# Start-up work rebalanced: last-skip weights, three-part adjacency and bias split on ScalarE and VectorE instead of GpSimd, with extra TensorE filler matmuls in the first group

A Trainium2 kernel in raw Bass, reviewed for correctness before it was run.

## The reference

~~~python
import numpy as np
import jax
import jax.numpy as jnp
def _softmax(x, axis=-1):
    return jax.nn.softmax(x, axis=axis)
def _gelu(x):
    return jax.nn.gelu(x, approximate=True)
def _silu(x):
    return jax.nn.silu(x)
def _sigmoid(x):
    return jax.nn.sigmoid(x)
def _layernorm(x, axis=-1, eps=1e-05):
    m = jnp.mean(x, axis=axis, keepdims=True)
    v = jnp.var(x, axis=axis, keepdims=True)
    return (x - m) / jnp.sqrt(v + eps)
def _scatter_add(tgt, idx, src, axis=0):
    return tgt.at[idx].add(src)
def _segment_sum(src, seg, n):
    return jax.ops.segment_sum(src, seg, n)
kernel_name = 'mk_adj_preln_d2_adj_r2_b007f1'
def setup_inputs(seed: int=0):
    np.random.seed(seed)
    _w = jnp.asarray
    def _rec_inputs():
        import jax
        import jax.numpy as jnp
        _gk = jax.random.key(seed)
        x = -0.000125 + 0.9999 * jax.random.normal(jax.random.fold_in(_gk, 1), (64, 128, 128), jnp.float32)
        _w = (1.0 + jnp.arange(128, dtype=jnp.float32)) ** (-0.5)
        _w = _w / _w.mean()
        _pij = jnp.clip(0.125 * _w[:, None] * _w[None, :], 0.0, 1.0)
        _a = jax.random.uniform(jax.random.fold_in(_gk, 2), (128, 128)) < _pij
        _a = jnp.logical_or(_a, jnp.swapaxes(_a, -1, -2))
        _a = jnp.logical_or(_a, jnp.eye(128, dtype=bool))
        _af = _a.astype(jnp.float32)
        _af = _af * jax.random.uniform(jax.random.fold_in(_gk, 3), (128, 128), jnp.float32, 0.05, 0.000488281)
        adj = _af
        return (x, adj)
    x, adj = _rec_inputs()
    def _L0_gnn_setup():
        import jax, jax.numpy as jnp
        import numpy as np
        B, T, D, H = (64, 1024, 128, 128)
        MAX_SKIP = 4
        def _lstm_last(Wih, Whh, bih, bhh, xs):
            N, _, Hd = xs.shape
            bias = bih + bhh
            def step(carry, x_t):
                h, c = carry
                g = x_t @ Wih.T + h @ Whh.T + bias
                i, f, gg, o = jnp.split(g, 4, axis=-1)
                c = jax.nn.sigmoid(f) * c + jax.nn.sigmoid(i) * jnp.tanh(gg)
                h = jax.nn.sigmoid(o) * jnp.tanh(c)
                return ((h, c), None)
            init = (jnp.zeros((N, Hd), xs.dtype), jnp.zeros((N, Hd), xs.dtype))
            (h_last, _), _ = jax.lax.scan(step, init, jnp.swapaxes(xs, 0, 1))
            return h_last
        key = jax.random.key(seed)
        ks = jax.random.split(key, 8)
        s = 0.05
        x = jax.random.normal(ks[0], (B, T, D), jnp.float32)
        adj = jax.random.uniform(ks[1], (T, T), jnp.float32) / T
        Wg0 = jax.random.normal(ks[2], (D, H), jnp.float32) * s
        bg0 = jnp.zeros((H,), jnp.float32)
        Wg1 = jax.random.normal(ks[3], (H, H), jnp.float32) * s
        bg1 = jnp.zeros((H,), jnp.float32)
        Wih = jax.random.normal(ks[4], (MAX_SKIP, 4 * H, H), jnp.float32) * s
        Whh = jax.random.normal(ks[5], (MAX_SKIP, 4 * H, H), jnp.float32) * s
        bih = jax.random.normal(ks[6], (MAX_SKIP, 4 * H), jnp.float32) * s
        bhh = jax.random.normal(ks[7], (MAX_SKIP, 4 * H), jnp.float32) * s
        return dict(x=x, adj=adj, Wg0=Wg0, bg0=bg0, Wg1=Wg1, bg1=bg1, Wih=Wih, Whh=Whh, bih=bih, bhh=bhh)
    _L0_gnn_all = _L0_gnn_setup()
    _L0_gnn_in = {k: v for k, v in _L0_gnn_all.items() if k in ('Wg0', 'bg0', 'Wg1', 'bg1', 'Wih', 'Whh', 'bih', 'bhh')}
    del _L0_gnn_all
    def _L1_gnn_setup():
        import jax, jax.numpy as jnp
        import numpy as np
        B, J, F_IN, F_OUT = (8192, 17, 128, 128)
        key = jax.random.key(seed)
        k1, k2, k3, k4 = jax.random.split(key, 4)
        gain = 1.414
        bound = gain * np.sqrt(6.0 / (F_IN + F_OUT))
        W = jax.random.uniform(k2, (3, F_IN, F_OUT), dtype=jnp.float32, minval=-bound, maxval=bound)
        stdv = 1.0 / np.sqrt(F_OUT)
        bias = jax.random.uniform(k4, (F_OUT,), dtype=jnp.float32, minval=-stdv, maxval=stdv)
        return {'x': jax.random.normal(k1, (B, J, F_IN), dtype=jnp.float32), 'W': W, 'adj': jax.random.uniform(k3, (J, J), dtype=jnp.float32), 'bias': bias}
    _L1_gnn_all = _L1_gnn_setup()
    _L1_gnn_in = {k: v for k, v in _L1_gnn_all.items() if k in ('W', 'bias')}
    del _L1_gnn_all
    return {'x': x, 'adj': adj, 'L0_gnn_Wg0': _L0_gnn_in['Wg0'], 'L0_gnn_bg0': _L0_gnn_in['bg0'], 'L0_gnn_Wg1': _L0_gnn_in['Wg1'], 'L0_gnn_bg1': _L0_gnn_in['bg1'], 'L0_gnn_Wih': _L0_gnn_in['Wih'], 'L0_gnn_Whh': _L0_gnn_in['Whh'], 'L0_gnn_bih': _L0_gnn_in['bih'], 'L0_gnn_bhh': _L0_gnn_in['bhh'], 'L1_gnn_W': _L1_gnn_in['W'], 'L1_gnn_bias': _L1_gnn_in['bias']}
def reference(x, adj, L0_gnn_Wg0, L0_gnn_bg0, L0_gnn_Wg1, L0_gnn_bg1, L0_gnn_Wih, L0_gnn_Whh, L0_gnn_bih, L0_gnn_bhh, L1_gnn_W, L1_gnn_bias):
    import jax
    import jax.numpy as jnp
    def _L0_gnn_ref(x, adj, Wg0, bg0, Wg1, bg1, Wih, Whh, bih, bhh):
        import jax, jax.numpy as jnp
        import numpy as np
        B, T, D, H = (64, 1024, 128, 128)
        MAX_SKIP = 4
        def _lstm_last(Wih, Whh, bih, bhh, xs):
            N, _, Hd = xs.shape
            bias = bih + bhh
            def step(carry, x_t):
                h, c = carry
                g = x_t @ Wih.T + h @ Whh.T + bias
                i, f, gg, o = jnp.split(g, 4, axis=-1)
                c = jax.nn.sigmoid(f) * c + jax.nn.sigmoid(i) * jnp.tanh(gg)
                h = jax.nn.sigmoid(o) * jnp.tanh(c)
                return ((h, c), None)
            init = (jnp.zeros((N, Hd), xs.dtype), jnp.zeros((N, Hd), xs.dtype))
            (h_last, _), _ = jax.lax.scan(step, init, jnp.swapaxes(xs, 0, 1))
            return h_last
        h = jax.nn.relu(jnp.einsum('ts,bsh->bth', adj, x @ Wg0 + bg0))
        h = jax.nn.relu(jnp.einsum('ts,bsh->bth', adj, h @ Wg1 + bg1))
        Bv, Tv, Hd = h.shape
        for p in range(1, MAX_SKIP + 1):
            nw = Tv // p
            wins = h[:, :nw * p, :].reshape(Bv * nw, p, Hd)
            last = _lstm_last(Wih[p - 1], Whh[p - 1], bih[p - 1], bhh[p - 1], wins)
            idx = jnp.arange(nw) * p + (p - 1)
            h = h.at[:, idx, :].set(last.reshape(Bv, nw, Hd))
        return h
    def _L1_gnn_ref(x, W, adj, bias):
        import jax, jax.numpy as jnp
        import numpy as np
        B, J, F_IN, F_OUT = (8192, 17, 128, 128)
        adj_0 = jnp.diag(jnp.diagonal(adj))
        adj_1 = jnp.triu(adj, k=1)
        adj_2 = jnp.tril(adj, k=-1)
        h = jnp.einsum('bjf,kfo->kbjo', x, W)
        out = jnp.einsum('ij,bjo->bio', adj_0, h[0]) + jnp.einsum('ij,bjo->bio', adj_1, h[1]) + jnp.einsum('ij,bjo->bio', adj_2, h[2])
        return out + bias[None, None, :]
    h = jnp.maximum(_layernorm(x, axis=-1), 0.0)
    x = x + _L0_gnn_ref(h, adj, L0_gnn_Wg0, L0_gnn_bg0, L0_gnn_Wg1, L0_gnn_bg1, L0_gnn_Wih, L0_gnn_Whh, L0_gnn_bih, L0_gnn_bhh)
    h = jnp.maximum(_layernorm(x, axis=-1), 0.0)
    x = x + _L1_gnn_ref(h, L1_gnn_W, adj, L1_gnn_bias)
    return x
_drawn_inputs = setup_inputs
def setup_inputs(seed=0):
    import zlib
    import numpy as np
    out = dict(_drawn_inputs(seed))
    spreads = {'L0_gnn_bg0': (0.0, 0.8), 'L0_gnn_bg1': (0.0, 0.8)}
    factors = {'L0_gnn_Wg0': 6.16,
     'L0_gnn_Wg1': 3.951,
     'L0_gnn_Wih': 2.943,
     'L0_gnn_Whh': 8.0,
     'L0_gnn_bih': 3.232,
     'L0_gnn_bhh': 3.281}
    for name, (base, spread) in spreads.items():
        noise = np.random.default_rng([zlib.crc32(name.encode()), seed]).standard_normal(out[name].shape)
        drawn = base * np.exp(spread * noise) if base else spread * noise
        out[name] = jnp.asarray(drawn.astype(out[name].dtype))
    for name, factor in factors.items():
        out[name] = (out[name] * factor).astype(out[name].dtype)
    return out
~~~

## The kernel before

This version passed the check below.

Parts that the change does not touch are left out, as marked.

~~~python
from collections import namedtuple
from contextlib import ExitStack
import concourse.bass as bass
from concourse import mybir
F32 = mybir.dt.float32
F32R = mybir.dt.float32r
ALU = mybir.AluOpType
ACT = mybir.ActivationFunctionType
B, T, D = 64, 128, 128
G = 16
GROUPS = B // G
HB = G // 2
STREAMS = 2
PACK = 512 // T
QUARTERS = 4
HBANKS = HB // PACK
EPS = 1e-5
ADJ_PARTS = 3
I, F, C, O = range(4)
FIRST_STEP = (I, C, O)
LATER_STEP = (I, C, F, O)
F_READ = LATER_STEP.index(F) + 1
SKIPS = (1, 2, 3, 4)
def lstm_units():
    units = []
    for p in SKIPS:
        chunks = max(1, (T // p) * HB // 512)
        nw = (T // p) // chunks
        for c in range(chunks):
            for j in range(p):
                for s in range(STREAMS):
                    units.append((p, s, j, c * nw, nw, FIRST_STEP if j == 0 else LATER_STEP))
    return units
UNITS = lstm_units()
GATES_BEFORE = [sum(len(u[5]) for u in UNITS[:k]) for k in range(len(UNITS) + 1)]
GATES = GATES_BEFORE[-1]
def ends_last_skip(k):
    p, s, j = UNITS[k][:3]
    return p == SKIPS[-1] and j == p - 1
STEPS_OF = [2 if u[5] == FIRST_STEP else 3 if ends_last_skip(k) else 4 for k, u in enumerate(UNITS)]
STEPS_BEFORE = [sum(STEPS_OF[:k]) for k in range(len(UNITS) + 1)]
STEPS = STEPS_BEFORE[-1]
def last_unit(k, s):
    return next((n for n in range(k - 1, -1, -1) if UNITS[n][1] == s), None)
LAST_OF = [last_unit(len(UNITS), s) for s in range(STREAMS)]
LOWS = len(UNITS) - STREAMS
WARM = 16
ADJP, OUTP = "adj", "out"
Plan = namedtuple("Plan", [
    "at",
    "after_f",
    "chunks",
    "read_after",
    "read_ahead",
    "out_before",
])
def both(n):
    return (ADJP, n), (OUTP, n - 1)
START = {(1, 1): ((ADJP, 0),), (2, 0): both(1), (2, 1): both(2), (2, 2): both(3),
         (3, 0): both(4), (3, 1): both(5), (3, 2): both(6)}
STEADY = Plan(
    at={**START, (4, 0): both(7), (4, 1): both(8), (4, 2): both(9), (5, 0): both(10), (5, 1): ((OUTP, 10),),
        (7, 4): ((ADJP, 11),), (9, 0): both(12), (10, 1): ((OUTP, 12),),
        (13, 4): ((ADJP, 13),), (15, 0): both(14), (15, 2): both(15), (16, 1): ((OUTP, 15),)},
    after_f=(11, 13), chunks=((0, 3), (3, 3), (6, 3), (9, 2), (11, 2), (13, 3)),
    read_after={2: 0, 3: 1, 4: 2, 5: 3}, read_ahead={10: 4, 16: 5}, out_before={7: 4, 11: 5, 17: 6})
LATE = Plan(
    at={**START, (4, 0): ((OUTP, 6),), (7, 4): ((ADJP, 7),), (9, 0): both(8), (10, 1): ((OUTP, 8),),
        (13, 4): ((ADJP, 9),), (15, 0): both(10), (15, 2): both(11), (16, 1): ((OUTP, 11),)},
    after_f=(7, 9), chunks=((0, 3), (3, 3), (6, 1), (7, 2), (9, 3), (12, 4)),
    read_after={2: 0, 3: 1, 4: 2}, read_ahead={10: 3, 16: 4}, out_before={7: 3, 11: 4, 17: 5})
CHUNKS = len(STEADY.chunks)
TAIL = range(LATE.chunks[-1][0], G)
NORM_AT, SPLIT_AT = 0, 2
CELL_EARLY = (1, 2, 15)
def chunk_of(plan, n):
    c = next(c for c, (first, size) in enumerate(plan.chunks) if first <= n < first + size)
    return c, n == plan.chunks[c][0], n == sum(plan.chunks[c]) - 1
LN_STATS_AT = {4 + k: range(3 * k, min(3 * k + 3, G)) for k in range(6)}
LN_COMBINE_AT = 10
LN_APPLY_AT = {12 + k: (2 * k, 2 * k + 1) for k in range(G // 2)}
LN_RELU_AT = {15: 0, 19: 1}
def program(nc, x_tbd, adj_t, wg0, bg0_col, wg1, bg1, wih_t, whh_t, bih_t, bhh_t, w_l1, bias, out_tbd):
    with ExitStack() as ctx:
        def sb(name, shape, dt=F32):
            return ctx.enter_context(nc.sbuf_tensor(name, shape, dt))
        def sem(name):
            return ctx.enter_context(nc.semaphore(name))
        X = sb("X", [T, B, D])
# ... lines 90 to 93 left out
        U = sb("U", [128, STREAMS, HB * T])
        Z = sb("Z", [128, STREAMS, HB * T])
        Y = sb("Y", [T, STREAMS, HB * D])
        UK = sb("UK", [128, 4, ADJ_PARTS * T])
        HH = sb("HH", [128, STREAMS, T, HB], F32R)
        HL = sb("HL", [128, STREAMS, T, HB], F32R)
        HF = sb("HF", [128, STREAMS, HB // 2, T, 2])
        SH = sb("SH", [128, STREAMS, 512], F32R)
        SL = sb("SL", [128, STREAMS, 512], F32R)
        GT = sb("GT", [128, STREAMS, 4, 512])
        CS = sb("CS", [128, STREAMS, 512])
        IC = sb("IC", [128, STREAMS, 512])
        TC = sb("TC", [128, STREAMS, 512])
        HT = sb("HT", [128, STREAMS, 512])
        WI = sb("WI", [D, 4, 4 * D])
        WH = sb("WH", [D, 3, 4 * D])
        WIH = sb("WIH", [D, 4, 4 * D], F32R)
        WIL = sb("WIL", [D, 4, 4 * D], F32R)
        WHH = sb("WHH", [D, 3, 4 * D], F32R)
        WHL = sb("WHL", [D, 3, 4 * D], F32R)
        ADJ = sb("ADJ", [T, T])
# ... lines 115 to 123 left out
        BIAS = sb("BIAS", [T, D])
        BIASH = sb("BIASH", [T, D], F32R)
        BIAS2 = sb("BIAS2", [T, D], F32R)
        TWO = sb("TWO", [T, T], F32R)
        BI = sb("BI", [D, 16])
        BH = sb("BH", [D, 16])
        BG = sb("BG", [D, 16])
        ONES = sb("ONES", [T, D])
        IDENT = sb("IDENT", [128, 128])
# ... lines 133 to 140 left out
        LN = sb("LN", [T, 5, G])
        VE2 = sb("VE2", [T, G])
        RS2 = sb("RS2", [T, G])
        NHALF = sb("NHALF", [T, G])
        PS = ctx.enter_context(nc.psum_tensor("PS", [128, 8, 512], F32))
        x_quarter = [sem(f"x_quarter{q}") for q in range(QUARTERS)]
        x_rest = sem("x_rest")
        w_adj = sem("w_adj")
        w_gcn = sem("w_gcn")
        w_lstm = sem("w_lstm")
        w_late = sem("w_late")
        consts = sem("consts")
        split_w = sem("split_w")
        bias_ready = sem("bias_ready")
        rowsum_mm = sem("rowsum_mm")
        bn1 = sem("bn1")
        ln_step = sem("ln_step")
        var1 = sem("var1")
        rs1 = sem("rs1")
# ... lines 160 to 190 left out
        h3_second = sem("h3_second")
        bias_parts = sem("bias_parts")
        uk_mm = sem("uk_mm")
        uk_sb = sem("uk_sb")
        out_mm = sem("out_mm")
        stored = sem("stored")
        COMBINE = 5
        def bank(s, n):
            return PS[:, 4 * s + n, :]
        def as_batches(ap):
            return ap.rearrange("p (b t) -> p b t", b=PACK)
        def windows(h, s, p, j, w0, nw):
            first = p * w0 + j
            return h[:, s, first:first + p * (nw - 1) + 1:p, :]
        def full_windows(s, p, j, w0, nw):
            first = p * w0 + j
            return HF[:, s, :, first:first + p * (nw - 1) + 1:p, :].rearrange("p c w e -> p w c e")
        def as_pairs(ap):
            return ap.rearrange("p w (c e) -> p w c e", e=2)
        def wait_apart(eng, sem, count, met, met_count):
            count = count if isinstance(count, int) else eng.snap(count)
            eng.wait_ge(met, met_count)
            eng.wait_ge(sem, count)
        block = ctx.enter_context(nc.Block())
        @block.sync
        def _(sp):
            for q in range(QUARTERS):
                part = slice(q * G // QUARTERS, (q + 1) * G // QUARTERS)
                sp.dma_start(X[:, part, :], x_tbd[:, part, :]).then_inc(x_quarter[q], 16)
                if q == 0:
                    sp.dma_start(ADJ[:, :], adj_t).then_inc(w_adj, 16)
            sp.dma_start(WG0[:, :], wg0).then_inc(w_gcn, 16)
            sp.dma_start(BG0[:, :], bg0_col).then_inc(w_gcn, 16)
            sp.dma_start(WG1[:, :], wg1).then_inc(w_gcn, 16)
            sp.dma_start(BG1[:, :], bg1.rearrange("(a n) -> a n", a=1).broadcast_to([T, D])).then_inc(w_gcn, 16)
            sp.dma_start(BI[:, :], bih_t).then_inc(w_gcn, 16)
            sp.dma_start(BH[:, :], bhh_t).then_inc(w_gcn, 16)
            sp.dma_start(WI[:, :, :], wih_t).then_inc(w_lstm, 16)
            sp.dma_start(WH[:, :, :], whh_t).then_inc(w_lstm, 16)
            sp.dma_start(WL1[:, :, :], w_l1).then_inc(w_late, 16)
            sp.dma_start(BIAS[:, :], bias.rearrange("(a n) -> a n", a=1).broadcast_to([T, D])).then_inc(w_late, 16)
            for g in range(1, GROUPS):
                sp.dma_start(X[:, g * G:(g + 1) * G, :], x_tbd[:, g * G:(g + 1) * G, :]).then_inc(x_rest, 16)
            def store(i, plan):
                for c, (first, size) in enumerate(plan.chunks):
                    sp.wait_ge(out_ready, CHUNKS * i + c + 1)
                    part = bass.ds(i * G + first, size)
                    sp.dma_start(out_tbd[:, part, :], X[:, part, :]).then_inc(stored, 16)
            with sp.Fori(0, GROUPS - 2) as i:
                store(i, STEADY)
            store(GROUPS - 2, LATE)
            store(GROUPS - 1, STEADY)
            sp.wait_ge(stored, 16 * GROUPS * CHUNKS)
        @block.gpsimd
        def _(pool):
            pool.memset(ONES[:, :], 1.0).then_inc(consts, 1)
            pool.memset(NHALF[:, :], -0.5).then_inc(consts, 1)
            def rstd(ve, var, count, rs, done, lo, hi):
                pool.wait_ge(var, count)
                pool.tensor_tensor(rs[:, lo:hi], ve[:, lo:hi], NHALF[:, lo:hi], ALU.pow).then_inc(done, 1)
            pool.wait_ge(consts, 2)
            for q in range(QUARTERS):
                part = slice(q * G // QUARTERS, (q + 1) * G // QUARTERS)
                rstd(VE1, var1, 2 * q + 2, RS1, rs1, part.start, part.stop)
                pool.wait_ge(rs1, q + 1)
                pool.tensor_tensor(SHIFT1[:, part], MINUS1[:, part], RS1[:, part], ALU.mult).then_inc(shift1, 1)
            pool.wait_ge(w_lstm, 32)
            done = 0
            for p in range(4):
                pairs = [(WI[:, p, :], WIH[:, p, :], WIL[:, p, :])]
                if p:
                    pairs.append((WH[:, p - 1, :], WHH[:, p - 1, :], WHL[:, p - 1, :]))
                for w, high, low in pairs:
                    pool.tensor_copy(high, w).then_inc(split_w, 1)
                    done += 1
                    pool.wait_ge(split_w, done)
                    pool.tensor_tensor(low, w, high.bitcast(F32), ALU.subtract).then_inc(split_w, 1)
                    done += 1
            pool.memset(IDENT[:, :], 0.0).then_inc(consts, 1)
            pool.wait_ge(consts, 3)
            pool.affine_select(out=IDENT[:, :], in_=IDENT[:, :], compare_op=ALU.not_equal, fill=1.0,
                               base=0, pattern=[[-1, 128]], channel_multiplier=1).then_inc(consts, 1)
            pool.wait_ge(consts, 4)
            pool.wait_ge(w_adj, 16)
            for k, (op, sign) in enumerate(((ALU.is_equal, 1), (ALU.is_gt, 1), (ALU.is_gt, -1))):
                pool.affine_select(out=ADJ3[:, k, :], in_=ADJ[:, :], compare_op=op, fill=0.0,
                                   base=0, pattern=[[-sign, T]], channel_multiplier=sign).then_inc(consts, 1)
            pool.wait_ge(consts, 7)
            pool.tensor_copy(ADJ3H[:, :, :], ADJ3[:, :, :]).then_inc(consts, 1)
            pool.wait_ge(consts, 8)
            pool.tensor_tensor(ADJ3L[:, :, :], ADJ3[:, :, :], ADJ3H[:, :, :].bitcast(F32),
                               ALU.subtract).then_inc(consts, 1)
            pool.wait_ge(w_late, 32)
            pool.memset(TWO[:, :].bitcast(F32), 0.0).then_inc(bias_parts, 1)
            pool.tensor_copy(BIASH[:, :], BIAS[:, :]).then_inc(bias_parts, 1)
            pool.wait_ge(bias_parts, 2)
            pool.memset(TWO[0:2, :].bitcast(F32), 1.0).then_inc(bias_parts, 1)
            pool.tensor_tensor(BIAS2[:, :], BIAS[:, :], BIASH[:, :].bitcast(F32), ALU.subtract).then_inc(bias_parts, 1)
            pool.wait_ge(bias_parts, 4)
            pool.tensor_copy(BIAS2[0:1, :], BIASH[0:1, :].bitcast(F32)).then_inc(bias_parts, 1)
            def group(i, more):
                if more:
                    rstd(VE1, var1, 2 * (QUARTERS + i + 1), RS1, rs1, 0, G)
                for s in range(STREAMS):
                    rstd(VE2, var2, 2 * STREAMS * i + 2 * s + 2, RS2, rs2, HB * s, HB * s + HB)
                    if s == 0:
                        pool.wait_ge(rs2, STREAMS * i + 1)
                        pool.tensor_tensor(SHIFT2[:, :], MINUS2[:, 0:HB], RS2[:, 0:HB], ALU.mult).then_inc(shift2, 1)
            with pool.Fori(0, GROUPS - 1) as i:
                group(i, True)
            group(GROUPS - 1, False)
        @block.tensor
        def _(pe):
            def graph_u(s, g, batches=range(HB)):
                first = isinstance(g, int) and g == 0
                if not first:
                    pe.wait_ge(h0_ready, STREAMS * (g - 1) + s + 1)
                for n in batches:
                    if first:
                        pe.wait_ge(h0_first, HB * s + n + 1)
                    mm = pe.matmul(as_batches(bank(s, 2 + n // PACK))[:, n % PACK, :],
                                   H0[:, s * HB + n, :], ADJ[:, :], start=True, stop=True)
                    if n % PACK == PACK - 1:
                        mm.then_inc(u_mm, 1)
            def graph_z(s, g, after_transpose):
                first = isinstance(g, int) and g == 0
                for n in range(HBANKS):
                    if first and s == 0:
                        pe.wait_ge(u_first, n + 1)
                    else:
                        pe.wait_ge(u_sb, 2 * HBANKS * g + (s - 1) * HBANKS + n + 1)
                    if after_transpose:
                        pe.wait_ge(x2_ready, 2 * HBANKS * (g - 1) + s * HBANKS + n + 1)
                    pe.matmul(bank(s, n), WG0[:, :], U[:, s, 512 * n:512 * n + 512],
                              start=True, stop=True).then_inc(z_mm, 1)
            def graph_y(s, g):
                for n in range(HB):
                    if n % PACK == 0:
                        pe.wait_ge(h1_ready, 2 * HBANKS * g + s * HBANKS + n // PACK + 1)
                    mm = pe.matmul(as_batches(bank(s, 2 + n // PACK))[:, n % PACK, :],
                                   Z[:, s, T * n:T * n + T], WG1[:, :], start=True, stop=True)
                    if n % PACK == PACK - 1:
                        mm.then_inc(y_mm, 1)
            def graph_v(s, g):
                for n in range(HB):
                    if n % PACK == 0:
                        pe.wait_ge(y_sb, 2 * HBANKS * g + s * HBANKS + n // PACK + 1)
                    mm = pe.matmul(as_batches(bank(s, n // PACK))[:, n % PACK, :],
                                   Y[:, s, D * n:D * n + D], ADJ[:, :], start=True, stop=True)
                    if n % PACK == PACK - 1:
                        mm.then_inc(v_mm, 1)
            def unit(k, i, plan):
                p, s, j, w0, nw, gates = UNITS[k]
                prev = last_unit(k, s)
                n = nw * HB
                if prev is None:
                    pe.wait_ge(h_high, 2 * HBANKS * i + HBANKS * (s + 1))
                    pe.wait_ge(h_low, 2 * HBANKS * i + HBANKS * s + 1)
                if s == 0 and j == 0 and w0 == 0 and isinstance(i, int) and i == 0:
                    pe.wait_ge(split_w, 4 * p - 2)
                if plan and k in plan.out_before:
                    pe.wait_ge(out_ready, CHUNKS * (i - 1) + plan.out_before[k])
                x_high, x_low = windows(HH, s, p, j, w0, nw), windows(HL, s, p, j, w0, nw)
                for m, q in enumerate(gates):
                    for what, b in plan.at.get((k, m), ()) if plan else ():
                        last_piece(what, b, i - 1, k, plan)
                    if j == 0 and p > 1 and m == 0:
                        pe.wait_ge(lstm_step, STEPS * i + STEPS_BEFORE[prev] + STEPS_OF[prev] - (1 if plan is None else 0))
                    if prev is not None:
                        read = UNITS[prev][5].index(q) if q in UNITS[prev][5] else 0
                        pe.wait_ge(gate_act, GATES * i + GATES_BEFORE[prev] + read + 1)
                    dst = bank(s, q)[:, 0:n].rearrange("p (w b) -> p w b", b=HB)
                    cols = slice(q * D, q * D + D)
                    pe.matmul(dst, WIH[:, p - 1, cols], x_high, start=True, stop=False)
                    pe.matmul(dst, WIL[:, p - 1, cols], x_high, start=False, stop=False)
                    if j == 0 and p > 1 and plan is None:
                        continue
                    if prev is None and m == 0:
                        pe.wait_ge(h_low, 2 * HBANKS * i + HBANKS * (s + 1))
                    if j == 0 and p > 1 and m == 0:
                        pe.wait_ge(h_out, LOWS * i + prev + 1)
                    mm = pe.matmul(dst, WIH[:, p - 1, cols], x_low, start=False, stop=(j == 0))
                    if j == 0:
                        mm.then_inc(gate_mm, 1)
                if j == 0 and p > 1 and plan is None:
                    pe.wait_ge(h_out, LOWS * i + prev + 1)
                    for q in gates:
                        pe.matmul(bank(s, q)[:, 0:n].rearrange("p (w b) -> p w b", b=HB),
                                  WIH[:, p - 1, q * D:q * D + D], x_low, start=False, stop=True).then_inc(gate_mm, 1)
                if j > 0:
                    pe.wait_ge(lstm_step, STEPS * i + STEPS_BEFORE[prev] + STEPS_OF[prev])
                    for q in gates:
# ... lines 383 to 388 left out
                        pe.matmul(dst, WHH[:, p - 2, cols], SL[:, s, 0:n], start=False,
                                  stop=True).then_inc(gate_mm, 1)
                for what, b in plan.at.get((k, len(gates)), ()) if plan else ():
                    last_piece(what, b, i - 1, k, plan)
# ... lines 393 to 399 left out
            def last_uk(g, n, ps):
# ... lines 401 to 406 left out
                if n < HB:
                    pe.matmul(dst, H3[:, n, :], adj, start=True, stop=True).then_inc(uk_mm, 1)
                else:
                    pe.matmul(dst, H3H[:, n - HB, :], adj_high, start=True, stop=False)
                    pe.matmul(dst, H3H[:, n - HB, :], adj_low, start=False, stop=False)
                    pe.matmul(dst, H3L[:, n - HB, :], adj_high, start=False, stop=True).then_inc(uk_mm, 1)
            def last_out(g, n, ps, plan):
                c, first, last = chunk_of(plan, n)
# ... lines 415 to 423 left out
                if last:
                    mm.then_inc(out_mm, 1)
            def last_piece(what, n, g, k, plan):
                c, first, last = chunk_of(plan, n)
                if what == ADJP:
# ... lines 429 to 433 left out
                else:
# ... lines 435 to 438 left out
                    last_out(g, n, bank(1, F), plan)
            pe.wait_ge(consts, 1)
            for n in range(WARM):
                pe.matmul(bank(1, 1)[:, 0:T], ONES[:, :], ONES[:, :], start=True, stop=True)
            pe.wait_ge(w_adj, 16)
            graph_u(0, 0)
            pe.matmul(bank(1, 0)[:, 0:T], ONES[:, :], ADJ[:, :], start=True, stop=True).then_inc(rowsum_mm, 1)
            graph_u(1, 0, range(PACK))
            pe.wait_ge(w_gcn, 6 * 16)
# ... lines 448 to 455 left out
            def units(i, plan):
                for k in range(len(UNITS)):
                    unit(k, i, plan)
            def next_graph(i):
                pe.wait_ge(gate_act, GATES * i + GATES_BEFORE[LAST_OF[0]] + len(LATER_STEP))
                graph_u(0, i + 1)
                transpose_h(0, i)
                pe.wait_ge(gate_act, GATES * i + GATES)
                graph_u(1, i + 1)
                transpose_h(1, i)
                graph_z(0, i + 1, True)
                graph_z(1, i + 1, True)
                for s in range(STREAMS):
                    graph_y(s, i + 1)
                for s in range(STREAMS):
                    graph_v(s, i + 1)
            units(0, None)
            pe.wait_ge(consts, 9)
            pe.wait_ge(w_late, 32)
            pe.wait_ge(bias_parts, 5)
            next_graph(0)
            with pe.Fori(1, GROUPS - 1) as i:
                units(i, STEADY)
                next_graph(i)
            i = GROUPS - 1
            units(i, LATE)
            ring = [bank(0, 2), bank(0, 3), bank(1, 2), bank(1, 3)]
            pe.wait_ge(gate_act, GATES * i + GATES_BEFORE[LAST_OF[0]] + len(LATER_STEP))
            last_uk(i - 1, TAIL[0], ring[0])
            transpose_h(0, i)
# ... lines 486 to 495 left out
            for n in range(G + lag):
# ... lines 497 to 500 left out
                if n >= lag:
                    c, first, last = chunk_of(STEADY, n - lag)
                    if first and c >= 4:
                        pe.wait_ge(out_ready, CHUNKS * i + c - 3)
                    last_out(i, n - lag, out_ring[c % 4], STEADY)
        @block.scalar
        def _(act):
            def relu_h0(s, g):
                act.wait_ge(norm1, G * (g - 1) + HB * (s + 1))
                part = H0[:, s * HB:(s + 1) * HB, :]
                act.activation(part, part, ACT.Relu).then_inc(h0_ready, 1)
            def copy_u(s, g):
                for n in range(HBANKS):
                    act.wait_ge(u_mm, 2 * HBANKS * g + s * HBANKS + n + 1)
                    act.activation(U[:, s, 512 * n:512 * n + 512], bank(s, 2 + n), ACT.Copy).then_inc(u_sb, 1)
            def relu_z(s, g):
                for n in range(HBANKS):
                    act.wait_ge(z_sb, 2 * HBANKS * g + s * HBANKS + n + 1)
                    part = Z[:, s, 512 * n:512 * n + 512]
                    act.activation(part, part, ACT.Relu).then_inc(h1_ready, 1)
            def high_h(s, g):
                for n in range(HBANKS):
                    act.wait_ge(v_mm, 2 * HBANKS * g + s * HBANKS + n + 1)
                    act.activation(HH[:, s, :, n * PACK:(n + 1) * PACK],
                                   as_batches(bank(s, n)).rearrange("p b t -> p t b"),
                                   ACT.Relu).then_inc(h_high, 1)
            def norm_relu_h3(i, batches):
                act.wait_ge(shift2, i + 1)
                for b in batches:
                    act.activation(H3[:, b, :], X[:, i * G + b, :], ACT.Relu,
                                   bias=SHIFT2[:, b:b + 1], scale=RS2[:, b:b + 1]).then_inc(h3_first, 1)
            def copy_uk(g, n, ps):
                act.wait_ge(uk_mm, G * g + n + 1)
                act.activation(UK[:, n % 4, :], ps[:, 0:ADJ_PARTS * T], ACT.Copy).then_inc(uk_sb, 1)
            act.wait_ge(consts, 2)
            act.activation(TC[:, 0, 0:G], NHALF[:, :], ACT.Sigmoid)
            for b in range(G):
                if b % (G // QUARTERS) == 0:
                    act.wait_ge(shift1, b // (G // QUARTERS) + 1)
                act.activation(H0[:, b, :], X[:, b, :], ACT.Relu, bias=SHIFT1[:, b:b + 1],
                               scale=RS1[:, b:b + 1]).then_inc(h0_first, 1)
            copy_u(1, 0)
# ... lines 543 to 545 left out
            high_h(1, 0)
            act.wait_ge(bias_ready, 1)
            def unit(k, i, plan):
                p, s, j, w0, nw, gates = UNITS[k]
                prev = last_unit(k, s)
                n = nw * HB
                if plan is None and j == 0 and prev is not None:
                    act.wait_ge(lstm_step, STEPS * i + STEPS_BEFORE[prev] + STEPS_OF[prev])
                elif p == 1 and prev is not None:
                    act.wait_ge(lstm_step, STEPS * i + STEPS_BEFORE[prev] + STEPS_OF[prev] - 1)
                for m, q in enumerate(gates):
                    for what, b in plan.at.get((k, m), ()) if plan else ():
                        if what == ADJP:
                            copy_uk(i - 1, b, bank(0, F))
                    act.wait_ge(gate_mm, GATES * i + GATES_BEFORE[k] + m + 1)
                    act.activation(GT[:, s, q, 0:n], bank(s, q)[:, 0:n],
                                   ACT.Tanh if q == C else ACT.Sigmoid,
                                   bias=BG[:, 4 * (p - 1) + q:4 * (p - 1) + q + 1]).then_inc(gate_act, 1)
                for what, b in plan.at.get((k, len(gates)), ()) if plan else ():
                    if what == ADJP:
                        copy_uk(i - 1, b, bank(0, F))
                if plan is LATE and k == len(UNITS) - 1:
                    copy_uk(i - 1, TAIL[0], bank(0, 2))
                act.wait_ge(cell_ready, len(UNITS) * i + k + 1)
                act.activation(TC[:, s, 0:n], CS[:, s, 0:n], ACT.Tanh).then_inc(tanh_ready, 1)
            def units(i, more, plan):
                for k in range(len(UNITS)):
                    unit(k, i, plan)
                    if more and k in LN_RELU_AT:
                        relu_h0(LN_RELU_AT[k], i + 1)
            def next_graph(i):
                for part in (copy_u, relu_z):
                    part(0, i + 1)
                    part(1, i + 1)
                norm_relu_h3(i, range(HB))
                high_h(0, i + 1)
                high_h(1, i + 1)
            units(0, True, None)
            next_graph(0)
            with act.Fori(1, GROUPS - 1) as i:
                units(i, True, STEADY)
                next_graph(i)
            i = GROUPS - 1
            units(i, False, LATE)
# ... lines 590 to 599 left out
        def _(dve):
# ... lines 601 to 603 left out
            def combine(st, done, count, before, minus, ve, var, lo, hi):
                diff, total, spread, square, both = (LN[:, n, lo:hi] for n in range(5))
                dve.wait_ge(done, count)
                dve.tensor_tensor(diff, st[:, lo:hi, 1], st[:, lo:hi, 4], ALU.subtract).then_inc(ln_step, 1)
                dve.tensor_tensor(total, st[:, lo:hi, 1], st[:, lo:hi, 4], ALU.add).then_inc(ln_step, 1)
                dve.tensor_tensor(spread, st[:, lo:hi, 2], st[:, lo:hi, 5], ALU.add).then_inc(ln_step, 1)
                dve.wait_ge(ln_step, before + 1)
                dve.tensor_tensor(square, diff, diff, ALU.mult).then_inc(ln_step, 1)
                dve.wait_ge(ln_step, before + 2)
                dve.tensor_scalar(minus[:, lo:hi], total, -0.5, None, ALU.mult).then_inc(var, 1)
                dve.wait_ge(ln_step, before + 4)
                dve.scalar_tensor_tensor(out=both, in0=square, scalar=D / 4, in1=spread,
# ... lines 616 to 635 left out
            def low_h(s, g, banks=range(HBANKS)):
                for n in banks:
                    dve.wait_ge(h_high, 2 * HBANKS * g + s * HBANKS + n + 1)
                    part = slice(n * PACK, (n + 1) * PACK)
                    dve.scalar_tensor_tensor(out=HL[:, s, :, part],
                                             in0=as_batches(bank(s, n)).rearrange("p b t -> p t b"), scalar=0.0,
                                             in1=HH[:, s, :, part].bitcast(F32),
                                             op0=ALU.max, op1=ALU.subtract).then_inc(h_low, 1)
            def unit_cell(k, i):
                p, s, j, w0, nw, gates = UNITS[k]
# ... lines 646 to 668 left out
            def unit_hidden(k, i, direct):
# ... lines 670 to 672 left out
                high, low, full = hidden_parts(k)
                dve.wait_ge(tanh_ready, len(UNITS) * i + k + 1)
                o, tc = GT[:, s, O, 0:n], TC[:, s, 0:n]
                if j == p - 1:
                    o, tc = (as_pairs(a.rearrange("p (w b) -> p w b", b=HB)) for a in (o, tc))
                if direct and j == p - 1 and p != SKIPS[-1]:
                    dve.tensor_tensor(high, o, tc, ALU.mult).then_inc(lstm_step, 1)
                    dve.tensor_tensor(full, o, tc, ALU.mult).then_inc(lstm_step, 1)
                    return
# ... lines 682 to 684 left out
                dve.wait_ge(lstm_step, steps - 1)
                dve.tensor_copy(high, full).then_inc(lstm_step, 1)
            def unit_low(k, i):
                if ends_last_skip(k):
                    return
                high, low, full = hidden_parts(k)
                dve.wait_ge(lstm_step, STEPS * i + STEPS_BEFORE[k] + STEPS_OF[k])
                dve.tensor_tensor(low, full, high.bitcast(F32), ALU.subtract).then_inc(h_out, 1)
            def add_x(s, i):
                for n in range(HBANKS):
# ... lines 695 to 702 left out
            def combine2(s, i, more):
                combine(ST2, bn2, G * i + HB * (s + 1), COMBINE * (QUARTERS + 3 * i + s + (1 if more else 0)),
                        MINUS2, VE2, var2, s * HB, s * HB + HB)
            def norm_h3(i):
                dve.wait_ge(rs2, STREAMS * i + 2)
                for b in range(HB, G):
                    dve.tensor_scalar(H3[:, b, :], X[:, i * G + b, :], MINUS2[:, b:b + 1], RS2[:, b:b + 1],
                                      ALU.add, ALU.mult).then_inc(norm2, 1)
            def split_h3(i):
                wait_apart(dve, norm2, HB * i + HB, x_quarter[0], 16)
                dve.tensor_scalar(H3H[:, :, :], H3[:, HB:G, :], 0.0, None, ALU.max).then_inc(h3_high, 1)
                wait_apart(dve, h3_high, i + 1, x_quarter[0], 16)
                dve.scalar_tensor_tensor(out=H3L[:, :, :], in0=H3[:, HB:G, :], scalar=0.0,
                                         in1=H3H[:, :, :].bitcast(F32),
                                         op0=ALU.max, op1=ALU.subtract).then_inc(h3_second, 1)
            def add_out(g, c, ps, plan):
                first, size = plan.chunks[c]
                dve.wait_ge(out_mm, CHUNKS * g + c + 1)
                part = bass.ds(g * G + first, size)
                dve.tensor_tensor(X[:, part, :], as_batches(ps)[:, 0:size, :], X[:, part, :],
                                  ALU.add).then_inc(out_ready, 1)
            for q in range(QUARTERS):
                lo, hi = q * G // QUARTERS, (q + 1) * G // QUARTERS
                dve.wait_ge(x_quarter[q], 16)
                stats1(0, range(lo, hi))
# ... lines 728 to 733 left out
            dve.wait_ge(rowsum_mm, 1)
            dve.tensor_scalar(BG0T[:, :], bank(1, 0)[:, 0:T], BG0[:, 0:1], None, ALU.mult).then_inc(bias_ready, 1)
            dve.wait_ge(bias_ready, 2)
            bias_z(0, 0)
# ... lines 738 to 745 left out
            def units(i, more, plan):
                for k in range(len(UNITS)):
                    if plan and k in plan.read_ahead:
                        add_out(i - 1, plan.read_ahead[k], bank(1, F), plan)
                    if k not in CELL_EARLY:
                        unit_cell(k, i)
                    if plan and k in plan.read_after:
                        add_out(i - 1, plan.read_after[k], bank(1, F), plan)
                    if more and k in LN_STATS_AT:
                        stats1(i + 1, LN_STATS_AT[k])
                    if more and k == LN_COMBINE_AT:
                        combine(ST1, bn1, G * i + 2 * G, COMBINE * (QUARTERS + 3 * i),
                                MINUS1, VE1, var1, 0, G)
                    if more and k in LN_APPLY_AT:
                        norm_h0(i + 1, QUARTERS + i + 1, LN_APPLY_AT[k])
                    unit_hidden(k, i, plan is None)
                    if k + 1 in CELL_EARLY:
                        unit_cell(k + 1, i)
                    unit_low(k, i)
                    if plan and k == NORM_AT:
                        norm_h3(i - 1)
                    if plan and k == SPLIT_AT:
                        split_h3(i - 1)
            def next_graph(i):
                add_x(0, i)
                stats2(0, i)
                add_x(1, i)
                bias_z(0, i + 1)
                combine2(0, i, True)
                bias_z(1, i + 1)
                bias_y(0, i + 1)
                bias_y(1, i + 1)
                stats2(1, i)
                low_h(0, i + 1)
                combine2(1, i, True)
                low_h(1, i + 1)
            units(0, True, None)
            next_graph(0)
            with dve.Fori(1, GROUPS - 1) as i:
                units(i, True, STEADY)
                next_graph(i)
            i = GROUPS - 1
            units(i, False, LATE)
# ... lines 789 to 800 left out
def kernel(**inputs):
# ... lines 802 to 824 left out
    for name, v in laid_out.items():
        v = np.ascontiguousarray(v)
        arrays[name] = v
        args.append(nc.dram_tensor(name, v.shape, _mybir.dt.from_np(v.dtype), kind="ExternalInput").ap())
    args.append(nc.dram_tensor("out_tbd", (T, B, D), _mybir.dt.float32, kind="ExternalOutput").ap())
# ... lines 830 to 833 left out
~~~

## The change

The GpSimd engine used to perform every high/low float32r split of the weights, the three-part adjacency and the bias before its per-group work. The change leaves it the weights of the first three skips. It moves the fourth skip's weights, the three-part adjacency and the bias to ScalarE (high part) and VectorE (low part), in slots between LSTM units of the first group. Constants with no late inputs are built earlier, and the weight load gets one semaphore per tensor. A few dummy matmuls in an idle bank keep TensorE busy where the first group would otherwise leave it waiting.

~~~diff
--- before.py
+++ after.py
@@ -53,8 +53,9 @@
     "read_after",
     "read_ahead",
     "out_before",
 ])
+FILL = {4: 6, 9: 6, 15: 5}
 def both(n):
     return (ADJP, n), (OUTP, n - 1)
 START = {(1, 1): ((ADJP, 0),), (2, 0): both(1), (2, 1): both(2), (2, 2): both(3),
          (3, 0): both(4), (3, 1): both(5), (3, 2): both(6)}
@@ -71,8 +72,13 @@
     read_after={2: 0, 3: 1, 4: 2}, read_ahead={10: 3, 16: 4}, out_before={7: 3, 11: 4, 17: 5})
 CHUNKS = len(STEADY.chunks)
 TAIL = range(LATE.chunks[-1][0], G)
 NORM_AT, SPLIT_AT = 0, 2
+POOL_SKIPS = 3
+LATE_HIGH_AT = {6: ("wi",), 7: ("wh",), 16: ("adj",), 17: ("bias",)}
+LATE_LOW_AT = {7: ("wi",), 9: ("wh",), 18: ("adj", "bias")}
+LATE_ROW_AT = 20
+LATE_ORDER = ("wi", "wh", "adj", "bias")
 CELL_EARLY = (1, 2, 15)
 def chunk_of(plan, n):
     c = next(c for c, (first, size) in enumerate(plan.chunks) if first <= n < first + size)
     return c, n == plan.chunks[c][0], n == sum(plan.chunks[c]) - 1
@@ -146,9 +152,12 @@
         x_quarter = [sem(f"x_quarter{q}") for q in range(QUARTERS)]
         x_rest = sem("x_rest")
         w_adj = sem("w_adj")
         w_gcn = sem("w_gcn")
-        w_lstm = sem("w_lstm")
+        w_ih = sem("w_ih")
+        w_hh = sem("w_hh")
+        late_high = sem("late_high")
+        late_low = sem("late_low")
         w_late = sem("w_late")
         consts = sem("consts")
         split_w = sem("split_w")
         bias_ready = sem("bias_ready")
@@ -206,8 +215,16 @@
             first = p * w0 + j
             return HF[:, s, :, first:first + p * (nw - 1) + 1:p, :].rearrange("p c w e -> p w c e")
         def as_pairs(ap):
             return ap.rearrange("p w (c e) -> p w c e", e=2)
+        def late_parts(what):
+            if what == "wi":
+                return WI[:, POOL_SKIPS, :], WIH[:, POOL_SKIPS, :], WIL[:, POOL_SKIPS, :]
+            if what == "wh":
+                return WH[:, POOL_SKIPS - 1, :], WHH[:, POOL_SKIPS - 1, :], WHL[:, POOL_SKIPS - 1, :]
+            if what == "adj":
+                return ADJ3[:, :, :], ADJ3H[:, :, :], ADJ3L[:, :, :]
+            return BIAS[:, :], BIASH[:, :], BIAS2[:, :]
         def wait_apart(eng, sem, count, met, met_count):
             count = count if isinstance(count, int) else eng.snap(count)
             eng.wait_ge(met, met_count)
             eng.wait_ge(sem, count)
@@ -224,10 +241,10 @@
             sp.dma_start(WG1[:, :], wg1).then_inc(w_gcn, 16)
             sp.dma_start(BG1[:, :], bg1.rearrange("(a n) -> a n", a=1).broadcast_to([T, D])).then_inc(w_gcn, 16)
             sp.dma_start(BI[:, :], bih_t).then_inc(w_gcn, 16)
             sp.dma_start(BH[:, :], bhh_t).then_inc(w_gcn, 16)
-            sp.dma_start(WI[:, :, :], wih_t).then_inc(w_lstm, 16)
-            sp.dma_start(WH[:, :, :], whh_t).then_inc(w_lstm, 16)
+            sp.dma_start(WI[:, :, :], wih_t).then_inc(w_ih, 16)
+            sp.dma_start(WH[:, :, :], whh_t).then_inc(w_hh, 16)
             sp.dma_start(WL1[:, :, :], w_l1).then_inc(w_late, 16)
             sp.dma_start(BIAS[:, :], bias.rearrange("(a n) -> a n", a=1).broadcast_to([T, D])).then_inc(w_late, 16)
             for g in range(1, GROUPS):
                 sp.dma_start(X[:, g * G:(g + 1) * G, :], x_tbd[:, g * G:(g + 1) * G, :]).then_inc(x_rest, 16)
@@ -244,8 +261,15 @@
         @block.gpsimd
         def _(pool):
             pool.memset(ONES[:, :], 1.0).then_inc(consts, 1)
             pool.memset(NHALF[:, :], -0.5).then_inc(consts, 1)
+            pool.memset(IDENT[:, :], 0.0).then_inc(consts, 1)
+            pool.wait_ge(consts, 3)
+            pool.affine_select(out=IDENT[:, :], in_=IDENT[:, :], compare_op=ALU.not_equal, fill=1.0,
+                               base=0, pattern=[[-1, 128]], channel_multiplier=1).then_inc(consts, 1)
+            pool.memset(TWO[:, :].bitcast(F32), 0.0).then_inc(bias_parts, 1)
+            pool.wait_ge(bias_parts, 1)
+            pool.memset(TWO[0:2, :].bitcast(F32), 1.0).then_inc(bias_parts, 1)
             def rstd(ve, var, count, rs, done, lo, hi):
                 pool.wait_ge(var, count)
                 pool.tensor_tensor(rs[:, lo:hi], ve[:, lo:hi], NHALF[:, lo:hi], ALU.pow).then_inc(done, 1)
             pool.wait_ge(consts, 2)
@@ -253,42 +277,26 @@
                 part = slice(q * G // QUARTERS, (q + 1) * G // QUARTERS)
                 rstd(VE1, var1, 2 * q + 2, RS1, rs1, part.start, part.stop)
                 pool.wait_ge(rs1, q + 1)
                 pool.tensor_tensor(SHIFT1[:, part], MINUS1[:, part], RS1[:, part], ALU.mult).then_inc(shift1, 1)
-            pool.wait_ge(w_lstm, 32)
+            pool.wait_ge(consts, 4)
+            pool.wait_ge(w_adj, 16)
+            for k, (op, sign) in enumerate(((ALU.is_equal, 1), (ALU.is_gt, 1), (ALU.is_gt, -1))):
+                pool.affine_select(out=ADJ3[:, k, :], in_=ADJ[:, :], compare_op=op, fill=0.0,
+                                   base=0, pattern=[[-sign, T]], channel_multiplier=sign).then_inc(consts, 1)
+            pool.wait_ge(w_ih, 16)
             done = 0
-            for p in range(4):
+            for p in range(POOL_SKIPS):
                 pairs = [(WI[:, p, :], WIH[:, p, :], WIL[:, p, :])]
                 if p:
+                    pool.wait_ge(w_hh, 16)
                     pairs.append((WH[:, p - 1, :], WHH[:, p - 1, :], WHL[:, p - 1, :]))
                 for w, high, low in pairs:
                     pool.tensor_copy(high, w).then_inc(split_w, 1)
                     done += 1
                     pool.wait_ge(split_w, done)
                     pool.tensor_tensor(low, w, high.bitcast(F32), ALU.subtract).then_inc(split_w, 1)
                     done += 1
-            pool.memset(IDENT[:, :], 0.0).then_inc(consts, 1)
-            pool.wait_ge(consts, 3)
-            pool.affine_select(out=IDENT[:, :], in_=IDENT[:, :], compare_op=ALU.not_equal, fill=1.0,
-                               base=0, pattern=[[-1, 128]], channel_multiplier=1).then_inc(consts, 1)
-            pool.wait_ge(consts, 4)
-            pool.wait_ge(w_adj, 16)
-            for k, (op, sign) in enumerate(((ALU.is_equal, 1), (ALU.is_gt, 1), (ALU.is_gt, -1))):
-                pool.affine_select(out=ADJ3[:, k, :], in_=ADJ[:, :], compare_op=op, fill=0.0,
-                                   base=0, pattern=[[-sign, T]], channel_multiplier=sign).then_inc(consts, 1)
-            pool.wait_ge(consts, 7)
-            pool.tensor_copy(ADJ3H[:, :, :], ADJ3[:, :, :]).then_inc(consts, 1)
-            pool.wait_ge(consts, 8)
-            pool.tensor_tensor(ADJ3L[:, :, :], ADJ3[:, :, :], ADJ3H[:, :, :].bitcast(F32),
-                               ALU.subtract).then_inc(consts, 1)
-            pool.wait_ge(w_late, 32)
-            pool.memset(TWO[:, :].bitcast(F32), 0.0).then_inc(bias_parts, 1)
-            pool.tensor_copy(BIASH[:, :], BIAS[:, :]).then_inc(bias_parts, 1)
-            pool.wait_ge(bias_parts, 2)
-            pool.memset(TWO[0:2, :].bitcast(F32), 1.0).then_inc(bias_parts, 1)
-            pool.tensor_tensor(BIAS2[:, :], BIAS[:, :], BIASH[:, :].bitcast(F32), ALU.subtract).then_inc(bias_parts, 1)
-            pool.wait_ge(bias_parts, 4)
-            pool.tensor_copy(BIAS2[0:1, :], BIASH[0:1, :].bitcast(F32)).then_inc(bias_parts, 1)
             def group(i, more):
                 if more:
                     rstd(VE1, var1, 2 * (QUARTERS + i + 1), RS1, rs1, 0, G)
                 for s in range(STREAMS):
@@ -346,12 +354,18 @@
                 if prev is None:
                     pe.wait_ge(h_high, 2 * HBANKS * i + HBANKS * (s + 1))
                     pe.wait_ge(h_low, 2 * HBANKS * i + HBANKS * s + 1)
                 if s == 0 and j == 0 and w0 == 0 and isinstance(i, int) and i == 0:
-                    pe.wait_ge(split_w, 4 * p - 2)
+                    if p <= POOL_SKIPS:
+                        pe.wait_ge(split_w, 4 * p - 2)
+                    else:
+                        pe.wait_ge(late_low, 2)
                 if plan and k in plan.out_before:
                     pe.wait_ge(out_ready, CHUNKS * (i - 1) + plan.out_before[k])
                 x_high, x_low = windows(HH, s, p, j, w0, nw), windows(HL, s, p, j, w0, nw)
+                if isinstance(i, int) and i == 0 and k in FILL:
+                    for n_fill in range(FILL[k]):
+                        pe.matmul(bank(0, F)[:, 0:T], ONES[:, :], ONES[:, :], start=True, stop=True)
                 for m, q in enumerate(gates):
                     for what, b in plan.at.get((k, m), ()) if plan else ():
                         last_piece(what, b, i - 1, k, plan)
                     if j == 0 and p > 1 and m == 0:
@@ -469,12 +483,14 @@
                     graph_y(s, i + 1)
                 for s in range(STREAMS):
                     graph_v(s, i + 1)
             units(0, None)
-            pe.wait_ge(consts, 9)
+            pe.wait_ge(consts, 4)
+            next_graph(0)
+            pe.wait_ge(consts, 7)
             pe.wait_ge(w_late, 32)
-            pe.wait_ge(bias_parts, 5)
-            next_graph(0)
+            pe.wait_ge(late_low, len(LATE_ORDER))
+            pe.wait_ge(bias_parts, 3)
             with pe.Fori(1, GROUPS - 1) as i:
                 units(i, STEADY)
                 next_graph(i)
             i = GROUPS - 1
@@ -528,8 +544,22 @@
                 act.wait_ge(shift2, i + 1)
                 for b in batches:
                     act.activation(H3[:, b, :], X[:, i * G + b, :], ACT.Relu,
                                    bias=SHIFT2[:, b:b + 1], scale=RS2[:, b:b + 1]).then_inc(h3_first, 1)
+            def late_split_high(what):
+                w, high, low = late_parts(what)
+                if what == "wi":
+                    act.wait_ge(w_ih, 16)
+                    act.wait_ge(w_hh, 16)
+                elif what == "adj":
+                    act.wait_ge(consts, 7)
+                elif what == "bias":
+                    act.wait_ge(w_late, 32)
+                act.activation(high, w, ACT.Copy).then_inc(late_high, 1)
+            def late_bias_row():
+                act.wait_ge(late_high, len(LATE_ORDER))
+                act.wait_ge(late_low, len(LATE_ORDER))
+                act.activation(BIAS2[0:1, :], BIASH[0:1, :].bitcast(F32), ACT.Copy).then_inc(bias_parts, 1)
             def copy_uk(g, n, ps):
                 act.wait_ge(uk_mm, G * g + n + 1)
                 act.activation(UK[:, n % 4, :], ps[:, 0:ADJ_PARTS * T], ACT.Copy).then_inc(uk_sb, 1)
             act.wait_ge(consts, 2)
@@ -570,8 +600,12 @@
                 act.activation(TC[:, s, 0:n], CS[:, s, 0:n], ACT.Tanh).then_inc(tanh_ready, 1)
             def units(i, more, plan):
                 for k in range(len(UNITS)):
                     unit(k, i, plan)
+                    for what in LATE_HIGH_AT.get(k, ()) if plan is None else ():
+                        late_split_high(what)
+                    if plan is None and k == LATE_ROW_AT:
+                        late_bias_row()
                     if more and k in LN_RELU_AT:
                         relu_h0(LN_RELU_AT[k], i + 1)
             def next_graph(i):
                 for part in (copy_u, relu_z):
@@ -714,8 +748,12 @@
                 wait_apart(dve, h3_high, i + 1, x_quarter[0], 16)
                 dve.scalar_tensor_tensor(out=H3L[:, :, :], in0=H3[:, HB:G, :], scalar=0.0,
                                          in1=H3H[:, :, :].bitcast(F32),
                                          op0=ALU.max, op1=ALU.subtract).then_inc(h3_second, 1)
+            def late_split_low(what):
+                w, high, low = late_parts(what)
+                dve.wait_ge(late_high, LATE_ORDER.index(what) + 1)
+                dve.tensor_tensor(low, w, high.bitcast(F32), ALU.subtract).then_inc(late_low, 1)
             def add_out(g, c, ps, plan):
                 first, size = plan.chunks[c]
                 dve.wait_ge(out_mm, CHUNKS * g + c + 1)
                 part = bass.ds(g * G + first, size)
@@ -761,8 +799,10 @@
                     unit_hidden(k, i, plan is None)
                     if k + 1 in CELL_EARLY:
                         unit_cell(k + 1, i)
                     unit_low(k, i)
+                    for what in LATE_LOW_AT.get(k, ()) if plan is None else ():
+                        late_split_low(what)
                     if plan and k == NORM_AT:
                         norm_h3(i - 1)
                     if plan and k == SPLIT_AT:
                         split_h3(i - 1)
~~~

## The check

The check is the build for the chip, then a run in the instruction-level simulator with its race detector on. The run must end, and the outputs must be finite and agree with the reference within bounds. The ways it can end:

A. it passes
B. a data race: two accesses to the same memory (SBUF, PSUM or DRAM) that nothing orders, a PSUM bank conflict among them
C. a semaphore race: a wait that different increments can meet, or an increment or clear that is not ordered with a wait and can change what the wait sees
D. deadlock or hang: instructions wait on each other for ever, whether the build finds the cycle, the simulator stops, or the run times out
E. NaN or inf turns up in an output or on the way
F. wrong values: finite, but they differ from the reference by more than the check allows
G. a read of memory that was never written or still holds another tile's data, or an access out of bounds
H. the build refuses the kernel: no space, an operand or instruction that the hardware rules do not allow, or a check of the builder such as low-precision accumulation
I. the chip stops the program with an error

## The review, before the run

`UNITS` has 22 entries: 0–3 are skip 1, 4–7 skip 2, 8–13 skip 3 and 14–21 skip 4. Even entries are stream 0.

**Filler matmuls (PSUM).** These deserve the least trust, because they write `bank(0, F)` with no wait of their own. Each site needs every earlier reader of that bank to be finished.
- k=4: the last readers are `high_h(0, 0)` and `low_h(0, 0)`, since HBANKS=2 puts the second half in bank 1. Unit 0 waits `h_high` ≥ 2 and then `h_low` ≥ 2, and unit 1 raises both to 4. Units 0–3 are `FIRST_STEP` and do not use F.
- k=9: the last F read belongs to unit 6. Unit 8 waits on `gate_act` for O with `read` = 3, so `GATES_BEFORE[6]+4`. The F read is unit 6's third increment, so it is covered.
- k=15: the last F read belongs to unit 12. Unit 14's O wait covers it in the same way.

The next writers (units 6, 10 and 16) are on TensorE and open with `start=True`. `copy_uk` and `last_uk` use this bank only when `plan` is set, and the filler runs only for `i == 0`. `ONES` is covered by the initial `consts` wait. The loop variable `n_fill` leaves `n` intact.

**`split_w`.** Three skips give 2, 6 and 10 increments, matching `4 * p - 2`. For p=4 TensorE waits `late_low` ≥ 2 at unit 14, which covers both `wi` and `wh`. Indices `WI[:, 3]` and `WH[:, 2]` match the use of `p - 1` and `p - 2`.

**`late_high` / `late_low`.** ScalarE issues wi, wh, adj, bias after units 6, 7, 16 and 17. VectorE consumes them in the same order at 7, 9, 18 and 18, waiting for `LATE_ORDER.index(what) + 1`. Each semaphore has one incrementing engine. VectorE's reads of `WI`, `WH`, `ADJ3` and `BIAS` are ordered through ScalarE's waits on `w_ih`, `w_hh`, `consts` 7 and `w_late` 32.

**`bias_parts`.** GpSimd increments it twice and ScalarE once.
- GpSimd's `wait_ge(bias_parts, 1)` must not be met by ScalarE's increment.
- ScalarE's increment follows `late_high` ≥ 4, hence `consts` ≥ 7. GpSimd produces that only after passing its own wait, so the order is fixed.
- TensorE's wait for 3 needs all three increments.

**`BIAS2`.** VectorE writes all rows. ScalarE rewrites row 0 only after `late_low` ≥ 4, and its read of `BIASH` follows its own `late_high` ≥ 4. TensorE waits for `bias_parts` 3 before the loop that uses it.

**`consts`.** The count now ends at 7, and visible waits ask for 1, 2, 3, 4 and 7; the old waits for 8 and 9 are gone. `IDENT` is complete at 4, which TensorE awaits before `next_graph(0)` and its transposes. `ADJ3` is complete at 7, and TensorE awaits that before the first adjacency piece.

**Deadlock.**
- Unit 14 on TensorE needs VectorE past 9 and ScalarE past 7, and neither needs unit 14.
- VectorE at 18 needs ScalarE past 17, which needs only cells VectorE has already produced.
- `late_bias_row` after unit 20 needs VectorE's step 18, and `cell_ready` for unit 20 already implies it.
- GpSimd's new waits depend only on DMA and its own increments.

**Loops.** Splits are guarded by `plan is None`, so they run once. No new semaphore is counted inside a `Fori`.

**Dtypes and space.** ScalarE already writes float32r in `high_h`, and VectorE already writes it in `unit_low`. `ACT.Copy` is already used in `copy_u`. All operands start at partition 0. No SBUF buffer is added, and there is a net gain of three semaphores.

**Numerics.** `high` is still a rounded copy and `low` is still `w - high`. Row 0 plus row 1 of `BIAS2` under `TWO` still reconstructs the bias.

The remaining risk is a wait on `w_lstm`, or on an old `consts` or `split_w` count, in a part not shown.

Chances: A 88%, B 4%, C 2%, D 2%, E 0.5%, F 1%, G 0.5%, H 1.5%, I 0.5%.
Forecast: A.

## The result

The version passed the check. It also gave the right result on a Trainium2 chip.

## Which parts matter

Each of these was run through the same check:

- the change without its part at lines 269 to 354 (from `pool.memset(IDENT[:, :], 0.0).then_inc(consts, 1)`) of the kernel before: failed with a data race ("RaceCondition: Single-core race (core 0) / READ(IDENT) without proper synchronization with prior op WRITE(IDENT) which is Pool instruction #33, but this READ is only synchronized with Pool instructions through #31. / Prior Instruction I-228 :  PL Memset out=[dt.float32@IDENT_set:[[128, 128], [1, 128]]] mode=Const constant=0  update:S[consts]++1")

## Why

**IDENT, the place a run decides.** GpSimd now builds `IDENT` once, at the start, with a memset and an `affine_select`. `ONES` and `NHALF` bring `consts` to 1 and 2. The `IDENT` memset brings it to 3, and `pool.wait_ge(consts, 3)` can be met only when all three have finished. The `affine_select` then makes it 4. TensorE waits `pe.wait_ge(consts, 4)` before `next_graph(0)`.

The run that left out the part at lines 269 to 354 keeps the old tail as well, so `IDENT` is memset a second time. By then GpSimd has already passed `pool.wait_ge(consts, 4)`, and `consts` only grows. The old `pool.wait_ge(consts, 3)` is therefore met at once and does not wait for the second memset. The tool reports a read of `IDENT` not synchronized with "Pool instruction #33", only "through #31".

The reader is not named in the printed text. The numbers fit the `affine_select` directly after that memset. GpSimd's last binding wait, `pool.wait_ge(split_w, done)`, covers the final `tensor_copy`; the subtract follows it, then the memset. So early insertion and late deletion are one change.

By its line numbers that part also spans the TensorE `split_w` wait and the filler. With the old wait kept, skip 4 would ask for `split_w` 14 where GpSimd gives only 10. The run stopped on the race, so that stall is not shown.

**Split counts.** Three skips give 2 + 4 + 4 = 10 increments, and `4 * p - 2` asks for 2, 6 and 10. For skip 4 TensorE waits `pe.wait_ge(late_low, 2)`, which means both "wi" and "wh".

ScalarE raises `late_high` in the order wi, wh, adj, bias (after units 6, 7, 16, 17), and VectorE waits `LATE_ORDER.index(what) + 1`. Listing the sites in another order than `LATE_ORDER` would let a wait be met by the wrong split (not run).

**Weight loads.** `w_lstm` with a wait for 32 becomes `w_ih` and `w_hh`, each waited at 16. Had one semaphore been kept and the first wait lowered to 16, increments of both loads could have met it. The Trainium skill's DMA page describes this: a shared count can fill before the earlier transfer has fully landed (not run).

**Row 0 of BIAS2.** VectorE writes all of `BIAS2`, then ScalarE overwrites row 0. `act.wait_ge(late_low, len(LATE_ORDER))` orders the two. TensorE waits for `bias_parts` 3, the full total, so it does not matter which engine incremented last. The order matters, since the VectorE write landing last would leave the low part in row 0. As the review notes, `cell_ready` for unit 20 already implies VectorE's step 18, so the `late_low` wait states an order that VectorE's queue also gives here (not run without it).

**Filler.** It writes `bank(0, F)` before units 4, 9 and 15 of the first group.
- Before unit 4, unit 0's waits on `h_high` 2 and `h_low` 2 cover the last readers.
- Before unit 9, unit 8's O gate waits `gate_act` for `GATES_BEFORE[6]+4`, past unit 6's F read at +3.
- Before unit 15, unit 14's O gate covers unit 12's F read in the same way.

Before unit 8 instead of unit 9, the filler would precede that wait (not run).

**Not settled.** No run shown isolates the filler, the late splits or the semaphore split. For those the passing run and the counts above are the support. `transpose_h` and parts of `last_uk` and `last_out` are not printed.

## On a chip

The version also gave the right result on a Trainium2 chip, so the pass carried over for that run. The Trainium skill's PSUM page says that simultaneous accesses by two engines to one bank and quadrant raise an error and that colliding reads mostly get wrong data; here the `gate_act`, `h_high` and `h_low` waits in the code exclude it for the filler. Whether the filler or the rebalancing saves time is not shown.

## The review in hindsight

The forecast was right. The steps that decided it were the bank-by-bank check of the filler against `gate_act`, and the matching of `split_w`, `late_low` and `bias_parts` counts to their waits.

The place it trusted least, the filler, is not tested alone by any run shown. The run that failed points at `IDENT`. On it the review said "`IDENT` is complete at 4, which TensorE awaits before `next_graph(0)`". That is correct, but it rests on two facts left unstated: `IDENT` is now written in one place only, and `pool.wait_ge(consts, 3)` is reached when no later increment can already have met it.

One deadlock line is loose. "VectorE at 18 needs ScalarE past 17, which needs only cells VectorE has already produced" omits TensorE's gates for those units and `norm1` for `relu_h0` after unit 15. Both hold: TensorE's new wait at unit 14 is served by VectorE's step 9, and the eight `norm1` increments come from VectorE's steps 12 to 15.

## What to carry to other kernels

When set-up work is moved earlier under a counting semaphore, confirm that the old copy is gone and recount every wait. A wait for a number that the semaphore has already passed does not wait for a later increment, even between two instructions of one engine, and the run with the old tail left in failed with a race that fits this. When one semaphore for several loads is split, give each load its own semaphore and wait for its full increment, since the Trainium skill's DMA page warns that a shared count can be met by the wrong transfer.
